# A change to a kernel

A Trainium2 kernel in Tile for eight cores. Each change is traced through the code before it is run; then its result is given, and at the end why.

## The inputs

From the reference program:

~~~python
kernel_name = 'mk_conv_seq_d2_conv_nchw64_dc40f8'
~~~

The reference program's inputs, by name, type and shape, before any split over the cores:

~~~text
x: bfloat16 [4, 64, 80, 80]
L0_conv_mask: bfloat16 [1, 1, 80, 80]
L1_conv_mask: bfloat16 [1, 1, 80, 80]
~~~

## The kernel

This version passes the check below.

~~~python
import numpy as np
import ml_dtypes
import concourse.bass as bass
import concourse.tile as tile
from concourse import mybir
from concourse.libnrt import PhysicalAddress, get_dma_mask_from_physical, logical_to_physical_core_id
from concourse.kernels.custom_comms.operand import DstId, remote_transfer
BF = mybir.dt.bfloat16
F32 = mybir.dt.float32
ACTF = mybir.ActivationFunctionType
ALU = mybir.AluOpType
AX = mybir.AxisListType
ET = mybir.EngineType
PSUM = bass.MemoryType.PSUM
W = 41
M0 = 42
FL = 1888
NT = 13
SC = 10.0
ESC = 1e-4
GRP = [list(range(8))]
CH = [(0, 4), (4, 7), (7, 10), (10, 13)]
XO = M0 + 42
def input_shard_spec():
    return {"x": ("core_a", None, None, None)}
def _tables():
    offs = [dy * W + dx for dy in (-1, 0, 1) for dx in (-1, 0, 1)]
    band = np.zeros((3, 128, 128), np.float32)
    for k in (-1, 0, 1):
        for m in range(128):
            for d in offs:
                r = m + d - 128 * k
                if 0 <= r < 128:
                    band[k + 1, r, m] = 1.0
    valid = np.zeros((128, 14), np.float32)
    for t in range(14):
        for p in range(128):
            y, x = divmod(128 * t + p, W)
            valid[p, t] = 0.0 if (y < 40 and x < 40) else -30000.0
    flags = np.ones((8, 128, 1), np.float32)
    flags[3::4, 70:] = 0.0
    return band, valid, flags
def _route(arm, peers, per):
    ps = arm.pa.phys
    base = arm.logical - arm.logical % 8
    taken, res = 0, []
    for r in peers:
        pd = logical_to_physical_core_id(base + r, arm.node_id_4, trn_type="TRN2")
        free = get_dma_mask_from_physical(ps, pd) & ~taken
        mine = [e for e in range(16) if free >> e & 1][:per]
        assert len(mine) == per, (ps, pd, per)
        m = sum(1 << e for e in mine)
        taken |= m
        res.append((PhysicalAddress.from_phys(pd), m))
    return res
def _engines(arm, src, dst):
    base = arm.logical - arm.logical % 8
    a = logical_to_physical_core_id(base + src, arm.node_id_4, trn_type="TRN2")
    b = logical_to_physical_core_id(base + dst, arm.node_id_4, trn_type="TRN2")
    return bin(get_dma_mask_from_physical(a, b)).count("1")
def kernel(tc, ins, outs):
    nc = tc.nc
    x = ins["x"]
    out = outs[0]
    band_np, valid_np, flags_np = _tables()
    d_id = nc.inline_tensor(np.eye(128).astype(ml_dtypes.bfloat16))
    d_cst = nc.inline_tensor(np.concatenate([valid_np, band_np[0], band_np[1], band_np[2]], axis=1).astype(np.float32))
    d_flag = nc.inline_tensor(flags_np.reshape(8 * 128, 1))
    pid = nc.partition_id()
    q = pid % 4
    with tc.tile_pool(name="const", bufs=1) as cp, \
         tc.tile_pool(name="img", bufs=1) as ip, \
         tc.tile_pool(name="small", bufs=2) as sp, \
         tc.tile_pool(name="pg", bufs=3, space=PSUM) as pg, \
         tc.tile_pool(name="po", bufs=1, space=PSUM) as po, \
         tc.tile_pool(name="pm", bufs=2, space=PSUM) as pm, \
         tc.manual_schedule():
        def rows41(ap, r0, n):
            return ap[:, M0 + W * r0: M0 + W * (r0 + n)].rearrange("p (a b) -> p a b", b=W)
        XX = ip.tile([128, 2, 40, 80], BF, name="XX")
        nc.sync.dma_start(XX[0:64, 0, 0:20], x[0, :, 0:40:2, :])
        nc.scalar.dma_start(XX[0:64, 0, 20:40], x[0, :, 40:80:2, :])
        nc.scalar.preload_act_table_set("natural_log_exp_and_others")
        identB = cp.tile([128, 128], BF, name="identB")
        nc.gpsimd.dma_start(identB[:], d_id[:, :])
        C = cp.tile([128, 398], F32, name="C")
        nc.gpsimd.dma_start(C[:], d_cst[:, :])
        flag = cp.tile([128, 1], F32, name="flag")
        nc.gpsimd.dma_start(flag[:], d_flag[bass.ds(pid * 128, 128), :])
        vbias = C[:, 0:14]
        bandF = [C[:, 14 + 128 * k:142 + 128 * k] for k in range(3)]
        PBs = [[ip.tile([128, FL], BF, name=f"PB{b}{v}") for v in range(2)] for b in range(2)]
        FFs = [ip.tile([128, 4, FL], BF, name=f"FF{b}") for b in range(2)]
        bTs = [ip.tile([128, 14, 2, 128], BF, name=f"bT{b}") for b in range(2)]
        As = [ip.tile([128, 13, 12, 42], BF, name=f"A{b}") for b in range(2)]
        Bs = [ip.tile([128, 14, 462], BF, name=f"B{b}") for b in range(2)]
        Ds = [ip.tile([128, 14, 462], BF, name=f"D{b}") for b in range(2)]
        Rs = [ip.tile([128, 11, 42], BF, name=f"R{b}") for b in range(2)]
        PLs = [ip.tile([128, 2, 451], BF, name=f"PL{b}") for b in range(2)]
        def zero_pb(e, b, v):
            P_ = PBs[b][v]
            e.memset(P_[:, 0:M0 + W], 0.0)
            e.memset(P_[:, M0 + 40 * W:FL], 0.0)
            c = 40 if v == 1 else 0
            e.memset(rows41(P_[:], 1, 39)[:, :, c:c + 1], 0.0)
        def zero_ff(e, b):
            e.memset(FFs[b][64:128, 0, FL - 1:FL], 0.0)
            e.memset(FFs[b][64:128, 1, FL - 41:FL], 0.0)
        zero_pb(nc.vector, 0, 1)
        zero_ff(nc.vector, 0)
        ones32 = cp.tile([128, 32], BF, name="ones32")
        nc.vector.memset(ones32[:], 1.0)
        onesb = cp.tile([128, 128], BF, name="onesb")
        nc.vector.memset(onesb[:], 1.0)
        eighth = cp.tile([128, 1], BF, name="eighth")
        nc.vector.memset(eighth[:], 0.125)
        zero_pb(nc.vector, 1, 1)
        zero_ff(nc.vector, 1)
        zero_pb(nc.gpsimd, 0, 0)
        zero_pb(nc.gpsimd, 1, 0)
        def zero_a(b):
            nc.gpsimd.memset(As[b][:, :, 0, :], 0.0)
            nc.gpsimd.memset(As[b][:, :, 1:12, 0:1], 0.0)
            nc.gpsimd.memset(As[b][:, :, 1:12, 41:42], 0.0)
        def zero_n(b):
            nc.gpsimd.memset(Rs[b][:], 0.0)
            nc.gpsimd.memset(Bs[b][0:41, 0, :], 0.0)
            nc.gpsimd.memset(Bs[b][:, 13, :], 0.0)
            nc.gpsimd.memset(Ds[b][0:1, 0, :], 0.0)
            nc.gpsimd.memset(PLs[b][:], 0.0)
        def dei(eng, b, v, h, r0, n):
            P_ = PBs[b][v]
            eng(rows41(P_[64 * h:64 * h + 64], r0 + h, n)[:, :, (1 - v):(1 - v) + 40], XX[64 * h:64 * h + 64, b, r0:r0 + n, (1 - v):80:2])
        xs = [None, None]
        Zps = [None, None]
        def PF(b, dq):
            FF, PB, bT = FFs[b], PBs[b], bTs[b]
            f = PB[1][0:64]
            dq.dma_start(FF[64:128, 0, 0:FL - 1], PB[1][0:64, 1:FL])
            dq.dma_start(FF[64:128, 1, 0:FL - W], PB[1][0:64, W:FL])
            dq.dma_start(FF[0:64, 2, bass.ds(q * 410 + XO, 451)], PB[1][0:64, bass.ds(q * 410 + XO, 451)])
            nc.gpsimd.tensor_copy(FF[0:64, 1], f)
            C2 = sp.tile([128, 16], F32, name="C2")
            nc.vector.memset(C2[:], 0.0)
            sq = sp.tile([128, 14, 64], F32, name="sq")
            pts = []
            for h in range(2):
                pt = pm.tile([128, 8, 128], BF, name="pt", tag="pm")
                pts.append(pt)
                lo, hi = 7 * h, 7 * h + 7
                for t in range(lo, hi):
                    nc.tensor.transpose(pt[:, t - lo, 0:64], PB[1][0:64, M0 + 128 * t:M0 + 128 * t + 128], identB[0:64, 0:64])
                nc.scalar.activation(sq[:, lo:hi], pt[:, 0:7, 0:64], ACTF.Square)
                if h == 1:
                    nc.vector.tensor_copy(FF[0:64, 0], f)
                yield
            for h in range(2):
                lo, hi = 7 * h, 7 * h + 7
                nc.vector.reduce_sum(C2[:, 1 + lo:1 + hi], sq[:, lo:hi], axis=AX.X)
                nc.scalar.copy(bT[:, lo:hi, 1, 0:64], pts[h][:, 0:7, 0:64])
                yield
            pn = pm.tile([128, 512], F32, name="pn", tag="pm")
            for k in range(3):
                nc.tensor.matmul(pn[:, 0:14], bandF[k], C2[:, k:k + 14], start=(k == 0), stop=(k == 2))
            yield
            n2 = sp.tile([128, 14], F32, name="n2")
            nc.vector.tensor_scalar(n2[:], pn[:, 0:14], ESC * ESC, None, op0=ALU.max)
            y0 = sp.tile([128, 14], F32, name="y0")
            nc.scalar.activation(y0[:], n2[:], ACTF.Ln)
            nc.scalar.activation(y0[:], y0[:], ACTF.Exp, scale=-0.5)
            nc.scalar.copy(FF[0:64, 3], f)
            yield
            ta = sp.tile([128, 14], F32, name="ta")
            nc.vector.scalar_tensor_tensor(ta[:], n2[:], -0.5, y0[:], op0=ALU.mult, op1=ALU.mult)
            nc.vector.tensor_tensor(ta[:], ta[:], y0[:], op=ALU.mult)
            nc.vector.scalar_tensor_tensor(y0[:], ta[:], 1.5, y0[:], op0=ALU.add, op1=ALU.mult)
            xn = sp.tile([128, 14], F32, name="xn")
            nc.vector.tensor_tensor(xn[:], n2[:], y0[:], op=ALU.mult)
            sl = sp.tile([128, 14], F32, name="sl")
            xhl = sp.tile([128, 4, 14], BF, name="xhl")
            nc.vector.tensor_copy(xhl[:, 0], xn[:])
            nc.vector.tensor_copy(xhl[:, 2:4], xn[:].unsqueeze(1).broadcast_to([128, 2, 14]))
            nc.vector.tensor_tensor(xhl[:, 1], xn[:], xhl[:, 0], op=ALU.subtract)
            nc.vector.tensor_scalar(sl[:], y0[:], SC, None, op0=ALU.mult)
            xs[b] = sl
            yield
            xp = pm.tile([56, 1024], BF, name="xp", tag="pm")
            nc.tensor.transpose(xp[:, 0:128], xhl[:].rearrange("p a b -> p (a b)"), identB[:])
            xr = sp.tile([56, 2, 128], BF, name="xr")
            nc.vector.tensor_scalar(xr[:, 1, :], xp[:, 0:128], -1.0, None, op0=ALU.mult)
            nc.vector.tensor_copy(xr[:, 0, :], xp[:, 0:128])
            dq.dma_start(FF[64:67, 3, XO:XO + 1792].rearrange("r (t f) -> r t f", f=128), xr[0:42, 1, :])
            dq.dma_start(FF[64:67, 2, XO:XO + 1792].rearrange("r (t f) -> r t f", f=128), xr[14:56, 0, :])
        def PR(b):
            PB, bT = PBs[b], bTs[b]
            for v in (1, 0):
                p0 = 64 if v else 0
                for h in range(2):
                    pt = pm.tile([128, 8, 128], BF, name="pt", tag="pm")
                    lo, hi = 7 * h, 7 * h + 7
                    for t in range(lo, hi):
                        nc.tensor.transpose(pt[:, t - lo, p0:128], PB[v][p0:128, M0 + 128 * t:M0 + 128 * t + 128], identB[p0:128, p0:128])
                    nc.scalar.copy(bT[:, lo:hi, v, p0:128], pt[:, 0:7, p0:128])
                    yield
        def zsum(b, t0, t1):
            for t in range(t0, t1):
                gq = t % 4
                nc.tensor.matmul(Zps[b][32 * gq:32 * gq + 32, 0:440].rearrange("p (a b) -> p a b", b=40), ones32[:], As[b][:, t, 1:12, 1:41], start=(t < 4), stop=(t >= 9), skip_group_check=True)
        def G(b):
            FF, A = FFs[b], As[b]
            def mv(i, off, K=128):
                a = FF[0:K, i, bass.ds(q * 410 + (M0 + off), 451)]
                return a.rearrange("p (a b) -> p a b", b=W)[:, :, 0:40]
            for t in range(NT):
                P = pg.tile([128, 512], F32, name="P")
                Pv = P[:, 0:440].rearrange("p (a b) -> p a b", b=40)
                for i, dy in enumerate((-1, 0, 1)):
                    off = dy * W - 1
                    nc.tensor.matmul(Pv, FF[:, 0, M0 + 128 * t + off:M0 + 128 * t + off + 128], mv(0, off), start=(i == 0), stop=False)
                yield
                off = -W + 1
                nc.tensor.matmul(Pv, FF[:, 1, M0 + 128 * t + off:M0 + 128 * t + off + 128], mv(1, off), start=False, stop=False)
                nc.tensor.matmul(Pv, FF[0:67, 3, XO + 128 * t:XO + 128 * t + 128], mv(2, 42, 67), start=False, stop=True)
                nc.scalar.activation(A[:, t, 1:12, 1:41], Pv, ACTF.Exp, bias=vbias[:, t:t + 1], scale=xs[b][:, t:t + 1])
                if t == 5:
                    Zps[b] = pg.tile([128, 512], F32, name="Zp", tag="z", bufs=1)
                if t in (5, 9):
                    zsum(b, t - 5, t - 1)
                yield
        def N(b, yq, wq):
            A, B, D, R = As[b], Bs[b], Ds[b], Rs[b]
            zsum(b, 8, 13)
            yield
            Zh = sp.tile([128, 440], BF, name="Zh")
            nc.scalar.copy(Zh[:], Zps[b][:, 0:440])
            yield
            zt = pm.tile([128, 512], F32, name="zt", tag="pm")
            for g in range(4):
                nc.tensor.matmul(zt[0:110, g:g + 1], Zh[:, 110 * g:110 * g + 110], eighth[:], start=True, stop=True)
            rz = sp.tile([110, 4], F32, name="rz")
            nc.vector.tensor_scalar(rz[:], zt[0:110, 0:4], 1e-20, None, op0=ALU.add)
            rc = sp.tile([110, 4], BF, name="rc")
            with nc.allow_low_precision("softmax normaliser in bf16 like the weights"):
                nc.vector.reciprocal(rc[:], rz[:])
            nc.vector.tensor_scalar(rc[:, 3:4], rc[:, 3:4], flag[0:110, 0:1], None, op0=ALU.mult)
            dg = sp.tile([110, 4, 110], BF, name="dg")
            nc.vector.tensor_tensor(dg[:], identB[0:110, 0:110].unsqueeze(1).broadcast_to([110, 4, 110]), rc[:].unsqueeze(2).broadcast_to([110, 4, 110]), op=ALU.mult)
            yield
            Rp = pm.tile([128, 512], F32, name="Rp", tag="pm")
            nc.tensor.matmul(Rp[:, 0:440], onesb[0:110, :], dg[:].rearrange("p a b -> p (a b)"), start=True, stop=True)
            nc.scalar.copy(R[:, :, 1:41], Rp[:, 0:440].rearrange("p (a b) -> p a b", b=40))
            yield
            Af = A[:].rearrange("p t a b -> p t (a b)")
            Rf = R[:].rearrange("p a b -> p (a b)")
            for (t0, t1) in CH:
                nc.vector.tensor_tensor(Af[:, t0:t1, 42:504], Af[:, t0:t1, 42:504], Rf.unsqueeze(1).broadcast_to([128, t1 - t0, 462]), op=ALU.mult)
                nc.sync.dma_start(B[41:128, t0:t1, :], Af[0:87, t0:t1, 0:462])
                yq.dma_start(B[0:41, t0 + 1:t1 + 1, :], Af[87:128, t0:t1, 0:462])
                yield
            for (t0, t1) in CH:
                nc.vector.tensor_tensor(Af[:, t0:t1, 42:504], Af[:, t0:t1, 42:504], B[:, t0:t1, :], op=ALU.add)
                nc.sync.dma_start(D[1:128, t0:t1, 1:462], Af[0:127, t0:t1, 42:503])
                wq.dma_start(D[0:1, t0 + 1:t1 + 1, 1:462], Af[127:128, t0:t1, 42:503])
                if t1 == 13:
                    wq.dma_start(D[1:17, 13, 1:462], B[0:16, 13, 0:461])
                yield
            for (t0, t1) in CH:
                nc.vector.tensor_tensor(Af[:, t0:t1, 43:504], Af[:, t0:t1, 43:504], D[:, t0:t1, 1:462], op=ALU.add)
                if t1 == 13:
                    nc.vector.tensor_tensor(D[0:17, 13, 1:462], D[0:17, 13, 1:462], B[0:17, 13, 1:462], op=ALU.add)
                yield
        def GM(b, O, vs):
            bT, A, D = bTs[b], As[b], Ds[b]
            for t in range(14):
                K = 128 if t < 13 else 17
                T = A[0:K, t, 1:12, :] if t < 13 else D[0:K, 13, :].rearrange("p (a b) -> p a b", b=42)
                for v in vs:
                    nc.tensor.matmul(O[v][:, 0:451].rearrange("p (a b) -> p a b", b=W), bT[0:K, t, v, :], T[:, :, 1:42], start=(t == 0), stop=(t == 13))
                yield
        def newO():
            return [po.tile([128, 512], F32, name=f"O{v}") for v in range(2)]
        def pl_copy(O, PL, v, p0, p1, eng):
            c = 1 - v
            src = O[v][p0:p1, 0:451].rearrange("p (a b) -> p a b", b=W)[:, :, c:c + 40]
            dst = PL[p0:p1, v, :].rearrange("p (a b) -> p a b", b=W)[:, :, c:c + 40]
            if eng is nc.vector:
                eng.tensor_copy(dst, src)
            else:
                eng.copy(dst, src)
        def EX(b):
            PL, PB = PLs[b], PBs[b]
            O = newO()
            with tc.collective(replica_groups=GRP, shared_outs=[PB[0][:], PB[1][:]], sems=3, stream=("x", b)) as cc:
                def send(k, parts):
                    for arm in tc.SwitchCoreId([ET.Pool], n=512):
                        rank = arm.logical % 8
                        g, qq = rank // 4, rank % 4
                        rt = _route(arm, [4 * g + i for i in range(4)] * len(parts), 4 // len(parts))
                        tr = []
                        for i, (v, h) in enumerate(parts):
                            j0 = 1 if (h or qq) else 0
                            j1 = 10 if (qq == 3 and not h) else 11
                            n = W * (j1 - j0)
                            o = M0 + W * (10 * qq + j0)
                            for pa, m in rt[4 * i:4 * i + 4]:
                                tr.append(remote_transfer(dst_ids=[DstId(rid=pa.rid, pnc=pa.pnc)], dma_engine_mask=m, remote_sem=cc.sems[k].sem, src=PL[64 * h:64 * h + 64, v, W * j0:W * j1], dst=PB[v][64 * h:64 * h + 64, o:o + n]))
                        cc.remote_dma_fused(tr)
                    cc.wait_inc(cc.sems[k], 16, acquire=[PB[v][64 * h:64 * h + 64] for v, h in parts])
                yield
                yield from GM(b, O, (1,))
                pl_copy(O, PL, 1, 0, 64, nc.scalar)
                send(0, [(1, 0)])
                yield
                yield from GM(b, O, (0,))
                pl_copy(O, PL, 1, 64, 128, nc.vector)
                pl_copy(O, PL, 0, 0, 128, nc.scalar)
                send(1, [(1, 1)])
                send(2, [(0, 0), (0, 1)])
                yield
        def FIN(b):
            O = newO()
            yield from GM(b, O, (0, 1))
            Y = sp.tile([64, 22, 80], BF, name="Y")
            for v in range(2):
                for h in range(2):
                    src = O[v][64 * h:64 * h + 64, 0:451].rearrange("p (a b) -> p a b", b=W)[:, :, (1 - v):(1 - v) + 40]
                    (nc.scalar.copy if v else nc.vector.tensor_copy)(Y[:, (1 - h):22:2, (1 - v):80:2], src)
            OUT = XX[:].rearrange("p b a c -> p (b a c)")
            with tc.collective(replica_groups=GRP, shared_outs=[XX[:]], sems=1, stream=("f", b)) as cc:
                for arm in tc.SwitchCoreId([ET.Pool], n=512):
                    rank = arm.logical % 8
                    g, qq = rank // 4, rank % 4
                    ((pa, m),) = _route(arm, [0], _engines(arm, rank, 0))
                    lo = 1 if qq == 0 else 2
                    hi = 21 if qq == 3 else 22
                    y0 = 20 * qq - 1 + lo
                    cc.remote_dma_fused([remote_transfer(dst_ids=[DstId(rid=pa.rid, pnc=pa.pnc)], dma_engine_mask=m, remote_sem=cc.sems[0].sem, src=Y[:].rearrange("p a b -> p (a b)")[:, lo * 80:hi * 80], dst=OUT[64 * g:64 * g + 64, y0 * 80:(y0 + hi - lo) * 80])])
                    if rank == 0:
                        cc.wait_inc(cc.sems[0], sum(_engines(arm, r, 0) for r in range(8)), acquire=[XX[:]])
            yield
        def store(b, eng):
            for g in range(2):
                eng.dma_start(out[2 * g + b].rearrange("c a e -> c (a e)"), XX[64 * g:64 * g + 64].rearrange("p b a c -> p (b a c)"))
        def drain(g):
            for _ in g:
                pass
        def step(g, n=1):
            for _ in range(n):
                if next(g, 0) == 0:
                    return
        def weave(main, plan):
            i = 0
            for _ in main:
                for fn in plan.get(i, ()):
                    fn()
                i += 1
            for k in sorted(plan):
                if k >= i:
                    for fn in plan[k]:
                        fn()
        def adv(g, n=1):
            return lambda: step(g, n)
        nc.sync.dma_start(XX[0:64, 1], x[1, :, 0:80:2, :])
        dei(nc.vector.tensor_copy, 0, 1, 0, 0, 20)
        dei(nc.scalar.copy, 0, 1, 0, 20, 20)
        pf0 = PF(0, nc.sync)
        pf1 = PF(1, nc.sync)
        pr0 = PR(0)
        pr1 = PR(1)
        step(pf0, 5)
        dei(nc.vector.tensor_copy, 1, 1, 0, 0, 40)
        step(pf0, 2)
        drain(pf0)
        nc.sync.dma_start(XX[64:128, 0], x[0, :, 1:80:2, :])
        nc.sync.dma_start(XX[64:128, 1], x[1, :, 1:80:2, :])
        zero_a(0)
        step(pf1, 1)
        zero_a(1)
        zero_n(0)
        zero_n(1)
        p = {1: [adv(pf1)], 3: [adv(pf1)], 4: [adv(pf1)],
             5: [lambda: dei(nc.vector.tensor_copy, 0, 1, 1, 0, 40)],
             6: [adv(pf1), lambda: dei(nc.vector.tensor_copy, 0, 0, 0, 0, 40)],
             8: [adv(pf1)], 10: [adv(pf1)], 12: [adv(pf1), lambda: dei(nc.vector.tensor_copy, 0, 0, 1, 0, 40)],
             14: [adv(pr0)], 17: [adv(pr0)], 18: [lambda: dei(nc.vector.tensor_copy, 1, 1, 1, 0, 40)], 20: [adv(pr0)],
             21: [lambda: dei(nc.vector.tensor_copy, 1, 0, 0, 0, 40)], 23: [adv(pr0)], 24: [lambda: dei(nc.vector.tensor_copy, 1, 0, 1, 0, 40)]}
        weave(G(0), p)
        drain(pf1)
        drain(pr0)
        def gplan(n, extra=None):
            p = {2: [adv(n)], 3: [adv(n)], 4: [adv(n)], 6: [adv(n)]}
            for i in range(12):
                p.setdefault(8 + i + i // 3, []).append(adv(n))
            for k, v in (extra or {}).items():
                p.setdefault(k, []).extend(v)
            return p
        n0 = N(0, nc.scalar, nc.gpsimd)
        weave(G(1), gplan(n0, {5: [adv(pr1)], 11: [adv(pr1)], 15: [adv(pr1)], 19: [adv(pr1)]}))
        drain(n0)
        drain(pr1)
        n1 = N(1, nc.scalar, nc.gpsimd)
        pf0 = PF(0, nc.gpsimd)
        ex0 = EX(0)
        step(ex0, 6)
        step(n1)
        step(ex0, 5)
        step(n1)
        step(ex0, 3)
        step(n1)
        step(ex0, 2)
        step(ex0, 4)
        step(n1)
        drain(ex0)
        step(n1)
        step(n1)
        step(pf0)
        step(n1)
        step(pf0)
        step(n1)
        step(pf0, 2)
        step(n1)
        step(pf0)
        step(pf0)
        step(n1)
        step(pf0)
        step(n1)
        drain(pf0)
        step(n1)
        ex1 = EX(1)
        step(n1)
        step(ex1, 5)
        step(n1)
        step(ex1, 3)
        step(n1)
        step(ex1, 3)
        drain(n1)
        drain(ex1)
        pf1 = PF(1, nc.gpsimd)
        pr0 = PR(0)
        pr1 = PR(1)
        weave(G(0), {4: [adv(pf1)], 5: [adv(pf1)], 6: [adv(pf1)], 7: [adv(pf1)], 9: [adv(pf1)], 11: [adv(pf1)], 13: [adv(pf1)], 15: [adv(pf1)],
                     16: [adv(pr0)], 18: [adv(pr0)], 20: [adv(pr0)], 22: [adv(pr0)]})
        drain(pf1)
        drain(pr0)
        n0 = N(0, nc.scalar, nc.gpsimd)
        weave(G(1), gplan(n0, {5: [adv(pr1)], 11: [adv(pr1)], 15: [adv(pr1)], 19: [adv(pr1)]}))
        drain(n0)
        drain(pr1)
        n1 = N(1, nc.scalar, nc.gpsimd)
        f0 = FIN(0)
        step(f0, 3)
        step(n1, 2)
        step(f0, 4)
        step(n1, 2)
        drain(f0)
        step(n1, 6)
        store(0, nc.scalar)
        step(n1, 3)
        f1 = FIN(1)
        step(f1, 4)
        step(n1)
        step(f1, 3)
        step(n1)
        step(f1, 3)
        drain(n1)
        drain(f1)
        store(1, nc.sync)
~~~

## The check

Each version is built for the chip and then run in the instruction-level simulator with its race detector on. The run must end, and the outputs must be finite and agree with the reference within bounds. A version can fail by a data race, a semaphore race, a deadlock, NaN or inf, wrong values, a read of memory that it has not written, or a refusal by the build. The simulator fills memory that was never written with NaN and refuses most reads of bytes that still belong to an earlier tile. Tile gives a tile its slot at its first write; tiles of one tag take their slots in the order in which the code first writes them, while other ready work may be reordered; a deadlock over slots is found when the kernel is built. The race detector takes semaphore waits and drains, with what follows from them, as order. Queue order serves between TensorE's matmuls and transposes, except in the row-tile case below; on another engine it does not order a compute instruction's write after an earlier compute instruction's read, whatever the distance. It also counts as data races, when nothing orders them, two engines on one PSUM bank and 32-partition quadrant, reads included; two matmuls from different row tiles of one tiling mode into one bank and quadrant; and two Pool instructions in which different Q7 cores both read or both write the same 16 partitions, the cores being counted from each operand's start partition. A wait on an engine's compute instruction covers its earlier compute instructions. Most reads of SBUF or PSUM bytes last written under another tensor's name are refused, padding included.

## Change 1, to the kernel above

~~~diff
--- before.py
+++ after.py
@@ -19,7 +19,8 @@
 SC = 10.0
 ESC = 1e-4
 GRP = [list(range(8))]
-CH = [(0, 4), (4, 7), (7, 10), (10, 13)]
+CH = [(0, 7), (7, 13)]
+SEG = [(0, 6), (6, 11)]
 XO = M0 + 42
 def input_shard_spec():
     return {"x": ("core_a", None, None, None)}
@@ -38,7 +39,7 @@
             y, x = divmod(128 * t + p, W)
             valid[p, t] = 0.0 if (y < 40 and x < 40) else -30000.0
     flags = np.ones((8, 128, 1), np.float32)
-    flags[3::4, 70:] = 0.0
+    flags[3::4, 60:] = 0.0
     return band, valid, flags
 def _route(arm, peers, per):
     ps = arm.pa.phys
@@ -78,6 +79,7 @@
         def rows41(ap, r0, n):
             return ap[:, M0 + W * r0: M0 + W * (r0 + n)].rearrange("p (a b) -> p a b", b=W)
         XX = ip.tile([128, 2, 40, 80], BF, name="XX")
+        YO = [XX, ip.tile([128, 2, 40, 80], BF, name="XX2")]
         nc.sync.dma_start(XX[0:64, 0, 0:20], x[0, :, 0:40:2, :])
         nc.scalar.dma_start(XX[0:64, 0, 20:40], x[0, :, 40:80:2, :])
         nc.scalar.preload_act_table_set("natural_log_exp_and_others")
@@ -202,18 +204,22 @@
                         nc.tensor.transpose(pt[:, t - lo, p0:128], PB[v][p0:128, M0 + 128 * t:M0 + 128 * t + 128], identB[p0:128, p0:128])
                     nc.scalar.copy(bT[:, lo:hi, v, p0:128], pt[:, 0:7, p0:128])
                     yield
-        def zsum(b, t0, t1):
+        def zsum(b, s_, t0, t1):
+            r0, r1 = SEG[s_]
+            n = 40 * (r1 - r0)
             for t in range(t0, t1):
                 gq = t % 4
-                nc.tensor.matmul(Zps[b][32 * gq:32 * gq + 32, 0:440].rearrange("p (a b) -> p a b", b=40), ones32[:], As[b][:, t, 1:12, 1:41], start=(t < 4), stop=(t >= 9), skip_group_check=True)
-        def G(b):
+                nc.tensor.matmul(Zps[b][32 * gq:32 * gq + 32, 0:n].rearrange("p (a b) -> p a b", b=40), ones32[:], As[b][:, t, 1 + r0:1 + r1, 1:41], start=(t < 4), stop=(t >= 9), skip_group_check=True)
+        def G(b, s_):
             FF, A = FFs[b], As[b]
+            r0, r1 = SEG[s_]
+            nr = r1 - r0
             def mv(i, off, K=128):
-                a = FF[0:K, i, bass.ds(q * 410 + (M0 + off), 451)]
+                a = FF[0:K, i, bass.ds(q * 410 + (M0 + off + W * r0), W * nr)]
                 return a.rearrange("p (a b) -> p a b", b=W)[:, :, 0:40]
             for t in range(NT):
                 P = pg.tile([128, 512], F32, name="P")
-                Pv = P[:, 0:440].rearrange("p (a b) -> p a b", b=40)
+                Pv = P[:, 0:40 * nr].rearrange("p (a b) -> p a b", b=40)
                 for i, dy in enumerate((-1, 0, 1)):
                     off = dy * W - 1
                     nc.tensor.matmul(Pv, FF[:, 0, M0 + 128 * t + off:M0 + 128 * t + off + 128], mv(0, off), start=(i == 0), stop=False)
@@ -221,68 +227,79 @@
                 off = -W + 1
                 nc.tensor.matmul(Pv, FF[:, 1, M0 + 128 * t + off:M0 + 128 * t + off + 128], mv(1, off), start=False, stop=False)
                 nc.tensor.matmul(Pv, FF[0:67, 3, XO + 128 * t:XO + 128 * t + 128], mv(2, 42, 67), start=False, stop=True)
-                nc.scalar.activation(A[:, t, 1:12, 1:41], Pv, ACTF.Exp, bias=vbias[:, t:t + 1], scale=xs[b][:, t:t + 1])
-                if t == 5:
+                nc.scalar.activation(A[:, t, 1 + r0:1 + r1, 1:41], Pv, ACTF.Exp, bias=vbias[:, t:t + 1], scale=xs[b][:, t:t + 1])
+                if t == 6:
                     Zps[b] = pg.tile([128, 512], F32, name="Zp", tag="z", bufs=1)
-                if t in (5, 9):
-                    zsum(b, t - 5, t - 1)
-                yield
-        def N(b, yq, wq):
+                if t in (6, 10):
+                    zsum(b, s_, t - 6, t - 2)
+                yield
+        def N(b, s_, yq, wq, mq=None):
             A, B, D, R = As[b], Bs[b], Ds[b], Rs[b]
-            zsum(b, 8, 13)
-            yield
-            Zh = sp.tile([128, 440], BF, name="Zh")
-            nc.scalar.copy(Zh[:], Zps[b][:, 0:440])
+            mq = mq or nc.sync
+            r0, r1 = SEG[s_]
+            nr = r1 - r0
+            w = 20 * nr
+            zsum(b, s_, 8, 13)
+            yield
+            Zh = sp.tile([128, 2 * w], BF, name=f"Zh{s_}")
+            nc.scalar.copy(Zh[:], Zps[b][:, 0:2 * w])
             yield
             zt = pm.tile([128, 512], F32, name="zt", tag="pm")
-            for g in range(4):
-                nc.tensor.matmul(zt[0:110, g:g + 1], Zh[:, 110 * g:110 * g + 110], eighth[:], start=True, stop=True)
-            rz = sp.tile([110, 4], F32, name="rz")
-            nc.vector.tensor_scalar(rz[:], zt[0:110, 0:4], 1e-20, None, op0=ALU.add)
-            rc = sp.tile([110, 4], BF, name="rc")
+            for g in range(2):
+                nc.tensor.matmul(zt[0:w, g:g + 1], Zh[:, w * g:w * g + w], eighth[:], start=True, stop=True)
+            rz = sp.tile([w, 2], F32, name=f"rz{s_}")
+            nc.vector.tensor_scalar(rz[:], zt[0:w, 0:2], 1e-20, None, op0=ALU.add)
+            rc = sp.tile([w, 2], BF, name=f"rc{s_}")
             with nc.allow_low_precision("softmax normaliser in bf16 like the weights"):
                 nc.vector.reciprocal(rc[:], rz[:])
-            nc.vector.tensor_scalar(rc[:, 3:4], rc[:, 3:4], flag[0:110, 0:1], None, op0=ALU.mult)
-            dg = sp.tile([110, 4, 110], BF, name="dg")
-            nc.vector.tensor_tensor(dg[:], identB[0:110, 0:110].unsqueeze(1).broadcast_to([110, 4, 110]), rc[:].unsqueeze(2).broadcast_to([110, 4, 110]), op=ALU.mult)
+            if r1 == 11:
+                nc.vector.tensor_scalar(rc[:, 1:2], rc[:, 1:2], flag[0:w, 0:1], None, op0=ALU.mult)
+            dg = sp.tile([w, 2, w], BF, name=f"dg{s_}")
+            nc.vector.tensor_tensor(dg[:], identB[0:w, 0:w].unsqueeze(1).broadcast_to([w, 2, w]), rc[:].unsqueeze(2).broadcast_to([w, 2, w]), op=ALU.mult)
             yield
             Rp = pm.tile([128, 512], F32, name="Rp", tag="pm")
-            nc.tensor.matmul(Rp[:, 0:440], onesb[0:110, :], dg[:].rearrange("p a b -> p (a b)"), start=True, stop=True)
-            nc.scalar.copy(R[:, :, 1:41], Rp[:, 0:440].rearrange("p (a b) -> p a b", b=40))
+            nc.tensor.matmul(Rp[:, 0:2 * w], onesb[0:w, :], dg[:].rearrange("p a b -> p (a b)"), start=True, stop=True)
+            nc.scalar.copy(R[:, r0:r1, 1:41], Rp[:, 0:2 * w].rearrange("p (a b) -> p a b", b=40))
             yield
             Af = A[:].rearrange("p t a b -> p t (a b)")
             Rf = R[:].rearrange("p a b -> p (a b)")
+            a0, a1 = 42 * (1 + r0), 42 * (1 + r1)
+            d0, d1 = 42 * r0, 42 * r1
+            y0 = 0 if r0 == 0 else 42 * (r0 + 1)
+            y1 = 42 * (r1 + 1) if r1 < 11 else 462
             for (t0, t1) in CH:
-                nc.vector.tensor_tensor(Af[:, t0:t1, 42:504], Af[:, t0:t1, 42:504], Rf.unsqueeze(1).broadcast_to([128, t1 - t0, 462]), op=ALU.mult)
-                nc.sync.dma_start(B[41:128, t0:t1, :], Af[0:87, t0:t1, 0:462])
-                yq.dma_start(B[0:41, t0 + 1:t1 + 1, :], Af[87:128, t0:t1, 0:462])
+                nc.vector.tensor_tensor(Af[:, t0:t1, a0:a1], Af[:, t0:t1, a0:a1], Rf[:, d0:d1].unsqueeze(1).broadcast_to([128, t1 - t0, d1 - d0]), op=ALU.mult)
+                mq.dma_start(B[41:128, t0:t1, y0:y1], Af[0:87, t0:t1, y0:y1])
+                yq.dma_start(B[0:41, t0 + 1:t1 + 1, y0:y1], Af[87:128, t0:t1, y0:y1])
                 yield
             for (t0, t1) in CH:
-                nc.vector.tensor_tensor(Af[:, t0:t1, 42:504], Af[:, t0:t1, 42:504], B[:, t0:t1, :], op=ALU.add)
-                nc.sync.dma_start(D[1:128, t0:t1, 1:462], Af[0:127, t0:t1, 42:503])
-                wq.dma_start(D[0:1, t0 + 1:t1 + 1, 1:462], Af[127:128, t0:t1, 42:503])
+                nc.vector.tensor_tensor(Af[:, t0:t1, a0:a1], Af[:, t0:t1, a0:a1], B[:, t0:t1, d0:d1], op=ALU.add)
+                mq.dma_start(D[1:128, t0:t1, d0 + 1:d1], Af[0:127, t0:t1, a0:a1 - 1])
+                wq.dma_start(D[0:1, t0 + 1:t1 + 1, d0 + 1:d1], Af[127:128, t0:t1, a0:a1 - 1])
                 if t1 == 13:
-                    wq.dma_start(D[1:17, 13, 1:462], B[0:16, 13, 0:461])
+                    wq.dma_start(D[1:17, 13, d0 + 1:d1], B[0:16, 13, d0:d1 - 1])
                 yield
             for (t0, t1) in CH:
-                nc.vector.tensor_tensor(Af[:, t0:t1, 43:504], Af[:, t0:t1, 43:504], D[:, t0:t1, 1:462], op=ALU.add)
+                nc.vector.tensor_tensor(Af[:, t0:t1, a0 + 1:a1], Af[:, t0:t1, a0 + 1:a1], D[:, t0:t1, d0 + 1:d1], op=ALU.add)
                 if t1 == 13:
-                    nc.vector.tensor_tensor(D[0:17, 13, 1:462], D[0:17, 13, 1:462], B[0:17, 13, 1:462], op=ALU.add)
-                yield
-        def GM(b, O, vs):
+                    nc.vector.tensor_tensor(D[0:17, 13, d0 + 1:d1], D[0:17, 13, d0 + 1:d1], B[0:17, 13, d0 + 1:d1], op=ALU.add)
+                yield
+        def GM(b, s_, O, vs):
             bT, A, D = bTs[b], As[b], Ds[b]
+            r0, r1 = SEG[s_]
             for t in range(14):
                 K = 128 if t < 13 else 17
                 T = A[0:K, t, 1:12, :] if t < 13 else D[0:K, 13, :].rearrange("p (a b) -> p a b", b=42)
                 for v in vs:
-                    nc.tensor.matmul(O[v][:, 0:451].rearrange("p (a b) -> p a b", b=W), bT[0:K, t, v, :], T[:, :, 1:42], start=(t == 0), stop=(t == 13))
+                    nc.tensor.matmul(O[v][:, W * r0:W * r1].rearrange("p (a b) -> p a b", b=W), bT[0:K, t, v, :], T[:, r0:r1, 1:42], start=(t == 0), stop=(t == 13))
                 yield
         def newO():
             return [po.tile([128, 512], F32, name=f"O{v}") for v in range(2)]
-        def pl_copy(O, PL, v, p0, p1, eng):
+        def pl_copy(O, PL, v, s_, p0, p1, eng):
             c = 1 - v
-            src = O[v][p0:p1, 0:451].rearrange("p (a b) -> p a b", b=W)[:, :, c:c + 40]
-            dst = PL[p0:p1, v, :].rearrange("p (a b) -> p a b", b=W)[:, :, c:c + 40]
+            r0, r1 = SEG[s_]
+            src = O[v][p0:p1, W * r0:W * r1].rearrange("p (a b) -> p a b", b=W)[:, :, c:c + 40]
+            dst = PL[p0:p1, v, W * r0:W * r1].rearrange("p (a b) -> p a b", b=W)[:, :, c:c + 40]
             if eng is nc.vector:
                 eng.tensor_copy(dst, src)
             else:
@@ -291,56 +308,74 @@
             PL, PB = PLs[b], PBs[b]
             O = newO()
             with tc.collective(replica_groups=GRP, shared_outs=[PB[0][:], PB[1][:]], sems=3, stream=("x", b)) as cc:
-                def send(k, parts):
+                def send(k, s_, parts):
+                    r0, r1 = SEG[s_]
+                    per = 4 // len(parts)
                     for arm in tc.SwitchCoreId([ET.Pool], n=512):
                         rank = arm.logical % 8
                         g, qq = rank // 4, rank % 4
-                        rt = _route(arm, [4 * g + i for i in range(4)] * len(parts), 4 // len(parts))
+                        rt = _route(arm, [4 * g + i for i in range(4)] * len(parts), per)
                         tr = []
                         for i, (v, h) in enumerate(parts):
-                            j0 = 1 if (h or qq) else 0
-                            j1 = 10 if (qq == 3 and not h) else 11
+                            j0 = max(r0, 1 if (h or qq) else 0)
+                            j1 = min(r1, 10 if (qq == 3 and not h) else 11)
                             n = W * (j1 - j0)
                             o = M0 + W * (10 * qq + j0)
                             for pa, m in rt[4 * i:4 * i + 4]:
                                 tr.append(remote_transfer(dst_ids=[DstId(rid=pa.rid, pnc=pa.pnc)], dma_engine_mask=m, remote_sem=cc.sems[k].sem, src=PL[64 * h:64 * h + 64, v, W * j0:W * j1], dst=PB[v][64 * h:64 * h + 64, o:o + n]))
                         cc.remote_dma_fused(tr)
-                    cc.wait_inc(cc.sems[k], 16, acquire=[PB[v][64 * h:64 * h + 64] for v, h in parts])
-                yield
-                yield from GM(b, O, (1,))
-                pl_copy(O, PL, 1, 0, 64, nc.scalar)
-                send(0, [(1, 0)])
-                yield
-                yield from GM(b, O, (0,))
-                pl_copy(O, PL, 1, 64, 128, nc.vector)
-                pl_copy(O, PL, 0, 0, 128, nc.scalar)
-                send(1, [(1, 1)])
-                send(2, [(0, 0), (0, 1)])
+                    return 4 * len(parts) * per
+                yield
+                yield from GM(b, 0, O, (1, 0))
+                pl_copy(O, PL, 1, 0, 0, 128, nc.scalar)
+                pl_copy(O, PL, 0, 0, 0, 128, nc.vector)
+                n0 = send(0, 0, [(1, 0), (1, 1), (0, 0), (0, 1)])
+                yield
+                yield from GM(b, 1, O, (1,))
+                pl_copy(O, PL, 1, 1, 0, 64, nc.scalar)
+                n1 = send(1, 1, [(1, 0)])
+                yield
+                yield from GM(b, 1, O, (0,))
+                pl_copy(O, PL, 1, 1, 64, 128, nc.vector)
+                pl_copy(O, PL, 0, 1, 0, 128, nc.scalar)
+                cc.wait_inc(cc.sems[0], n0, acquire=[PB[v][64 * h:64 * h + 64] for v, h in [(1, 0), (1, 1), (0, 0), (0, 1)]])
+                cc.wait_inc(cc.sems[1], n1, acquire=[PB[1][0:64]])
+                n2 = send(2, 1, [(1, 1), (0, 0), (0, 1)])
+                cc.wait_inc(cc.sems[2], n2, acquire=[PB[v][64 * h:64 * h + 64] for v, h in [(1, 1), (0, 0), (0, 1)]])
                 yield
         def FIN(b):
             O = newO()
-            yield from GM(b, O, (0, 1))
             Y = sp.tile([64, 22, 80], BF, name="Y")
-            for v in range(2):
-                for h in range(2):
-                    src = O[v][64 * h:64 * h + 64, 0:451].rearrange("p (a b) -> p a b", b=W)[:, :, (1 - v):(1 - v) + 40]
-                    (nc.scalar.copy if v else nc.vector.tensor_copy)(Y[:, (1 - h):22:2, (1 - v):80:2], src)
-            OUT = XX[:].rearrange("p b a c -> p (b a c)")
-            with tc.collective(replica_groups=GRP, shared_outs=[XX[:]], sems=1, stream=("f", b)) as cc:
-                for arm in tc.SwitchCoreId([ET.Pool], n=512):
-                    rank = arm.logical % 8
-                    g, qq = rank // 4, rank % 4
-                    ((pa, m),) = _route(arm, [0], _engines(arm, rank, 0))
-                    lo = 1 if qq == 0 else 2
-                    hi = 21 if qq == 3 else 22
-                    y0 = 20 * qq - 1 + lo
-                    cc.remote_dma_fused([remote_transfer(dst_ids=[DstId(rid=pa.rid, pnc=pa.pnc)], dma_engine_mask=m, remote_sem=cc.sems[0].sem, src=Y[:].rearrange("p a b -> p (a b)")[:, lo * 80:hi * 80], dst=OUT[64 * g:64 * g + 64, y0 * 80:(y0 + hi - lo) * 80])])
-                    if rank == 0:
-                        cc.wait_inc(cc.sems[0], sum(_engines(arm, r, 0) for r in range(8)), acquire=[XX[:]])
-            yield
+            OUT = YO[b][:].rearrange("p b a c -> p (b a c)")
+            def ycopy(s_):
+                r0, r1 = SEG[s_]
+                for v in range(2):
+                    for h in range(2):
+                        src = O[v][64 * h:64 * h + 64, W * r0:W * r1].rearrange("p (a b) -> p a b", b=W)[:, :, (1 - v):(1 - v) + 40]
+                        (nc.scalar.copy if v else nc.vector.tensor_copy)(Y[:, 2 * r0 + (1 - h):2 * r1:2, (1 - v):80:2], src)
+            with tc.collective(replica_groups=GRP, shared_outs=[YO[b][:]], sems=2, stream=("f", b)) as cc:
+                def send(s_):
+                    r0, r1 = SEG[s_]
+                    for arm in tc.SwitchCoreId([ET.Pool], n=512):
+                        rank = arm.logical % 8
+                        g, qq = rank // 4, rank % 4
+                        ((pa, m),) = _route(arm, [0], _engines(arm, rank, 0))
+                        lo = max(2 * r0, 1 if qq == 0 else 2)
+                        hi = min(2 * r1, 21 if qq == 3 else 22)
+                        y0 = 20 * qq - 1 + lo
+                        cc.remote_dma_fused([remote_transfer(dst_ids=[DstId(rid=pa.rid, pnc=pa.pnc)], dma_engine_mask=m, remote_sem=cc.sems[s_].sem, src=Y[:].rearrange("p a b -> p (a b)")[:, lo * 80:hi * 80], dst=OUT[64 * g:64 * g + 64, y0 * 80:(y0 + hi - lo) * 80])])
+                        if rank == 0 and s_ == 1:
+                            for k in range(2):
+                                cc.wait_inc(cc.sems[k], sum(_engines(arm, r, 0) for r in range(8)), acquire=[YO[b][:]])
+                yield
+                for s_ in range(2):
+                    yield from GM(b, s_, O, (0, 1))
+                    ycopy(s_)
+                    send(s_)
+                    yield
         def store(b, eng):
             for g in range(2):
-                eng.dma_start(out[2 * g + b].rearrange("c a e -> c (a e)"), XX[64 * g:64 * g + 64].rearrange("p b a c -> p (b a c)"))
+                eng.dma_start(out[2 * g + b].rearrange("c a e -> c (a e)"), YO[b][64 * g:64 * g + 64].rearrange("p b a c -> p (b a c)"))
         def drain(g):
             for _ in g:
                 pass
@@ -384,84 +419,110 @@
              8: [adv(pf1)], 10: [adv(pf1)], 12: [adv(pf1), lambda: dei(nc.vector.tensor_copy, 0, 0, 1, 0, 40)],
              14: [adv(pr0)], 17: [adv(pr0)], 18: [lambda: dei(nc.vector.tensor_copy, 1, 1, 1, 0, 40)], 20: [adv(pr0)],
              21: [lambda: dei(nc.vector.tensor_copy, 1, 0, 0, 0, 40)], 23: [adv(pr0)], 24: [lambda: dei(nc.vector.tensor_copy, 1, 0, 1, 0, 40)]}
-        weave(G(0), p)
+        weave(G(0, 0), p)
         drain(pf1)
+        NSTEP = [1, 3, 5, 8, 12, 15, 27, 30, 44, 47]
+        def put(p, base, steps, fn):
+            for o in steps:
+                p.setdefault(base + o, []).append(fn)
+        def stream(segs, p):
+            i = 0
+            for gen in segs:
+                for _ in gen:
+                    for fn in p.pop(i, ()):
+                        fn()
+                    i += 1
+            for k in sorted(p):
+                for fn in p.pop(k):
+                    fn()
+        def chain(*gs):
+            for g in gs:
+                yield from g
+        def layer(b0_extra, b1_extra, nxt):
+            pass
+        S = nc.sync
+        P_ = nc.gpsimd
+        n00, n01 = N(0, 0, S, P_), N(0, 1, S, P_)
+        n10, n11 = N(1, 0, S, P_), N(1, 1, nc.scalar, nc.scalar)
+        ex0 = EX(0)
+        p = {}
+        put(p, 0, NSTEP, adv(n00))
+        put(p, 26, NSTEP, adv(n01))
+        put(p, 52, NSTEP, adv(n10))
+        put(p, 6, [0], adv(pr0))
+        put(p, 8, [0], adv(pr0))
+        put(p, 14, [0, 4], adv(pr0))
+        put(p, 33, [0, 4, 8, 12], adv(pr1))
+        put(p, 52, [0], adv(ex0, 16))
+        put(p, 3, [0], lambda: nc.gpsimd.memset(YO[1][:], 0.0))
+        stream([G(0, 1), G(1, 0), G(1, 1)], {k: v for k, v in p.items() if k < 78})
+        drain(n01)
         drain(pr0)
-        def gplan(n, extra=None):
-            p = {2: [adv(n)], 3: [adv(n)], 4: [adv(n)], 6: [adv(n)]}
-            for i in range(12):
-                p.setdefault(8 + i + i // 3, []).append(adv(n))
-            for k, v in (extra or {}).items():
-                p.setdefault(k, []).extend(v)
-            return p
-        n0 = N(0, nc.scalar, nc.gpsimd)
-        weave(G(1), gplan(n0, {5: [adv(pr1)], 11: [adv(pr1)], 15: [adv(pr1)], 19: [adv(pr1)]}))
-        drain(n0)
         drain(pr1)
-        n1 = N(1, nc.scalar, nc.gpsimd)
         pf0 = PF(0, nc.gpsimd)
-        ex0 = EX(0)
-        step(ex0, 6)
-        step(n1)
+        ex1 = EX(1)
+        step(n11, 1)
+        step(ex0, 4)
+        step(n11, 1)
+        step(ex0, 2)
+        step(n11, 1)
+        step(ex0, 4)
+        step(n11, 1)
         step(ex0, 5)
-        step(n1)
-        step(ex0, 3)
-        step(n1)
-        step(ex0, 2)
-        step(ex0, 4)
-        step(n1)
+        step(n11, 2)
+        drain(n10)
         drain(ex0)
-        step(n1)
-        step(n1)
+        step(ex1, 3)
         step(pf0)
-        step(n1)
+        step(ex1, 2)
         step(pf0)
-        step(n1)
+        step(ex1, 2)
+        step(n11)
+        step(ex1, 2)
+        step(pf0)
+        step(n11)
+        step(ex1, 2)
+        step(pf0)
+        step(ex1, 2)
         step(pf0, 2)
-        step(n1)
-        step(pf0)
-        step(pf0)
-        step(n1)
-        step(pf0)
-        step(n1)
+        step(ex1, 3)
         drain(pf0)
-        step(n1)
-        ex1 = EX(1)
-        step(n1)
-        step(ex1, 5)
-        step(n1)
-        step(ex1, 3)
-        step(n1)
-        step(ex1, 3)
-        drain(n1)
+        drain(n11)
+        step(ex1, 15)
         drain(ex1)
         pf1 = PF(1, nc.gpsimd)
         pr0 = PR(0)
         pr1 = PR(1)
-        weave(G(0), {4: [adv(pf1)], 5: [adv(pf1)], 6: [adv(pf1)], 7: [adv(pf1)], 9: [adv(pf1)], 11: [adv(pf1)], 13: [adv(pf1)], 15: [adv(pf1)],
-                     16: [adv(pr0)], 18: [adv(pr0)], 20: [adv(pr0)], 22: [adv(pr0)]})
-        drain(pf1)
-        drain(pr0)
-        n0 = N(0, nc.scalar, nc.gpsimd)
-        weave(G(1), gplan(n0, {5: [adv(pr1)], 11: [adv(pr1)], 15: [adv(pr1)], 19: [adv(pr1)]}))
-        drain(n0)
+        p = {}
+        put(p, 4, [0, 1, 2, 3, 5, 7, 9, 11], adv(pf1))
+        put(p, 18, [0, 2, 4, 6], adv(pr0))
+        n00, n01 = N(0, 0, S, P_), N(0, 1, S, P_)
+        n10, n11 = N(1, 0, S, P_), N(1, 1, nc.scalar, P_)
+        put(p, 26, NSTEP, adv(n00))
+        put(p, 52, NSTEP, adv(n01))
+        put(p, 78, NSTEP, adv(n10))
+        put(p, 59, [0, 4, 8, 12], adv(pr1))
+        f0 = FIN(0)
+        put(p, 78, [0], adv(f0, 16))
+        stream([G(0, 0), G(0, 1), G(1, 0), G(1, 1)], {k: v for k, v in p.items() if k < 104})
+        drain(n01)
         drain(pr1)
-        n1 = N(1, nc.scalar, nc.gpsimd)
-        f0 = FIN(0)
+        step(n11, 1)
+        step(f0, 4)
+        step(n11, 1)
+        step(f0, 2)
+        step(n11, 1)
+        step(f0, 2)
+        step(n11, 1)
         step(f0, 3)
-        step(n1, 2)
-        step(f0, 4)
-        step(n1, 2)
+        step(n11, 2)
+        drain(n10)
         drain(f0)
-        step(n1, 6)
+        f1 = FIN(1)
+        step(n11, 1)
+        step(f1, 8)
+        step(n11, 1)
+        drain(n11)
+        drain(f1)
         store(0, nc.scalar)
-        step(n1, 3)
-        f1 = FIN(1)
-        step(f1, 4)
-        step(n1)
-        step(f1, 3)
-        step(n1)
-        step(f1, 3)
-        drain(n1)
-        drain(f1)
         store(1, nc.sync)
~~~

### Trace

1. The hunks, in order.
- `CH` becomes two chunks (7 and 6 tiles); `SEG` cuts the 11 query rows into 0..5 and 6..10; `flags` zero from 60.
- `YO` adds `XX2`, 12800 B per partition.
- `zsum`, `G` take a segment: PSUM `P`, `Zp`, rows of `A`; the Zp points move to t = 6 and 10.
- `N` takes a segment and a queue `mq`: `Zh`, `rz`, `rc`, `dg` get tags per segment; column ranges of `A`, `B`, `D`, `R` are cut.
- `GM`, `pl_copy`: columns `W*r0:W*r1` of `O`.
- `EX`: three sends over other parts, the waits moved to the end.
- `FIN`: two sends, two semaphores, destination `YO[b]`; `store` reads `YO[b]`.
- Schedule: `stream`/`put` replace `gplan`; `YO[1]` is memset on Pool.

2. Space. Per partition: XX and XX2 25600, constants about 2200, PB 15104, FF 30208, bT 14336, A 26208, B and D 51744, R 1848, PL 3608, and the small pool about 9.9 KB twice. That is about 191 KB against some 208 KiB usable (the Trainium skill, SBUF page). PSUM: `pg` 3 plus `z` 1, `po` 2, `pm` 2, eight banks. Fits.

3. Normaliser. For segment 0, nr = 6, w = 120; for segment 1, w = 100; both are legal partition counts. `Zh[:, w*g:w*g+w]` covers 240 and 200 columns, all written by `zsum` in four quadrants. Is the flag at the right place? Segment 1, g = 1 begins at global position 240+100 = 340; row 10 begins at 400, so p = 60. `flags[3::4, 60:]` agrees, and `rc[:, 1:2]` is that half.
`zsum` calls cover t 0..3, 4..7, 8..12; `start=(t < 4)` opens each quadrant once and t = 9..12 closes quadrants 1, 2, 3, 0.

4. Does a new `Zp` replace one that `N` still needs? It is created at t = 6, stream index 13 of a G. `n00` runs its last zsum and the Zh copy at 1 and 3, in G(0,1). `n01` does so at 27 and 29, and G(1,0) makes its Zp at 39. `n10` does so at 53 and 55, with G(1,1)'s Zp at 65. Layer two has the same offsets. Each old Zp is finished with before the next is written, so the one-slot tag cannot cycle.

5. Row border of the first shift. Segment 0: a = 42:294, d = 0:252, y = 0:294. Segment 1: a = 294:504, d = 252:462, y = 294:462. Segment 1's add reads `B[..., 252:462]`, so columns 252:294 (A row 6) come from segment 0's copy. Must that copy be multiplied but not yet added? The multiply and copy loop of segment 0 precedes its add loop, so it is. Are these copies issued before segment 1's add? `n00` does them at 12 and 15, while `n01`'s adds come at 53 and 56; `n10` does them at 64 and 67, before `n11` begins. Columns 294:462 are copied after segment 1's own multiply. The values match the uncut version.

6. Second shift. Segment 0 writes `D[..., 1:252]`, segment 1 `D[..., 253:462]`. Column 252 is then never written except in partition 0, tile 0. Is it read? The adds use 1:252 and 253:462. `GM` on t = 13 takes `T[:, r0:r1, 1:42]`, and column 252 is row 6, column 0, which that skips. The D-plus-B add on tile 13 skips it too. No unwritten byte is read.
In layer two the padding columns of A return to zero because the multiply uses the zero columns 0 and 41 of `R`.

7. `GM` in one bank twice. GM(b,1) starts with `start=True`, which clears the bits of the whole bank, not its data (the Trainium skill, PSUM page). Segment 0's group has ended, so its 246 columns stay intact. `pl_copy` and `ycopy` of segment 0 share the bank with the next matmuls; Tile orders same-bank accesses of two engines within a tensor. Scalar and Vector copy from different `O[v]` banks.

8. Is each N complete before its GM? EX(0) has 16 steps at index 52: open, 14 GM, send 0. `n00` finishes at 47. Segment 1 of `ex0` follows `drain(n01)`. `drain(n10)` precedes the first `ex1` step; its steps 3+2+2+2+2+2+3 = 16 end at send 0, and `drain(n11)` precedes the rest. In layer two `n00` ends at 73 and `f0` starts at 78; `n01` is drained before the rest of `f0`, `n10` before `f1`, and `n11` before segment 1 of `f1`, whose steps there reach at most 8. Every order holds.

9. Slots of `pm`. PF holds two `pt` tiles from its first step to its fourth, so any other allocation between would cycle. Layer-two `pf0` starts after `n11` has taken six steps, and `n11` takes `zt` and `Rp` at its third and fourth. `n10` is past its own, and EX uses `po` only. Layer-two `pf1` runs at 4..15, `pr0` from 18. No cycle. `pr0` is already spent in the first weave, so its later advances are empty. `po` is handed over only after a drain.

10. EX transfers. Rows: segment 0 sends j0 = 0 or 1 to 6, segment 1 sends 6 to 10 or 11; together they are the old range. Counts: four parts with per = 1 give 4·4·1 = 16, one part gives 4·1·4 = 16, three parts give 4·3·1 = 12. Four senders of the group each raise the semaphore once per engine, so the waits are met exactly. Both sends 0 and 1 precede any wait, so no core withholds what a peer needs.
Can `_route` run out? It needs 16 or 12 distinct engines, at most as many as before, but taken in another order; the masks are not printed, so this remains open.
The wait on `sems[0]` acquires whole PB halves while segment 1 may still be landing. The next local reads of PB[0] are in `pf0`, after `drain(ex0)` and its third wait; `pf1` follows `drain(ex1)`. How `acquire` is modelled is not printed.
Source overwrite: `PL` segment 1 copies touch columns 246:451 while send 0 reads 0:246; after send 1 the copies touch other partitions or the other `v`.

11. FIN. Segment 0 copies Y rows 0..11 and sends lo..12; segment 1 copies 12..21 and sends 12..21 or 22. `ycopy` shapes are 6 and 5 rows on both sides. Rank 0 waits both semaphores for the sum of the engines, after both sends. `XX2` is entirely written by `nc.gpsimd.memset(YO[1][:], 0.0)`, long before `f1` opens, so each core's store reads written bytes. XX's last local reads are the early `dei` copies, and `store(0)` follows `drain(f0)`.

12. Operands: Pool touches only SBUF (the memset); new DMAs keep partitions in dim 0; dynamic reads of FF end within the old 451-column window since W·r0 + W·nr ≤ 451.

13. No certain fault is left. The riskiest new access is segment 1's read of `B[..., 252:294]`, closed by segment 0's `y1 = 42 * (r1 + 1)` and its copy before its add. The residual risk is engine routing with one engine per transfer and the overlapping acquires. The forecast is a pass.

Verdict before the run: it passes the check (chance of passing: 75 in 100).

### Result

The version passed the check.

## Why change 1 passed

A near version read memory that it had not written, or went out of bounds:

~~~text
concourse.bass_interp.WorkerFailure: Worker process crashed during simulation: 2 (exit code 1), 3 (exit code 1), 4 (exit code 1), 5 (exit code 1), 6 (exit code 1), 7 (exit code 1), 8 (exit code 1)
Worker 2 raised RuntimeError: Attempt to read data for sbuf tensor XX2_125 (id: 7) accessed memory that's uninitialized
(The other workers' errors are in this exception's `raised`, and on stderr.)
~~~

From that version to this one:

~~~diff
--- before.py
+++ after.py
@@ -455,4 +455,5 @@
         put(p, 33, [0, 4, 8, 12], adv(pr1))
         put(p, 52, [0], adv(ex0, 16))
+        put(p, 3, [0], lambda: nc.gpsimd.memset(YO[1][:], 0.0))
         stream([G(0, 1), G(1, 0), G(1, 1)], {k: v for k, v in p.items() if k < 78})
         drain(n01)
~~~

`store` now reads `YO[b]`, and `YO[1]` is the new tile `XX2`. Every core runs the store, but `_route(arm, [0], ...)` sends `Y` only to rank 0. On the other seven cores, one line alone writes `XX2`: `nc.gpsimd.memset(YO[1][:], 0.0)`, put at stream index 3 of the first layer, long before `f1`. The near version differs in that line alone. Its message names `sbuf tensor XX2_125` as uninitialized and lists workers 2 to 8, seven of eight; the missing worker is likely rank 0, whose 80 image rows (21 + 20 + 20 + 19 from the four quarters) arrive for both groups.

`YO[0]` needs no fill, since it is `XX`, which the loads of `x` write on all 128 partitions of every core. That also protected the earlier kernel, whose `store` read `XX` for both images.

The rule is in the check's text and the message: a store's read of SBUF memory never written is refused. On the seven cores the bytes are only a filler.

The cuts hold as well: segment 0 fills `B` through column 293 (`0:294`) before its own add, and segment 1's add reads from 252.

On a chip. No chip run of this version is shown, and a pass in the simulator leaves that open.

The trace in hindsight. The forecast was right. Step 11 decided it: it named the memset and "each core's store reads written bytes". Step 13 ranked the read of `B[..., 252:294]` as riskiest, while the near version broke at `XX2`.
Step 7 is false: "Scalar and Vector copy from different `O[v]` banks". In `EX` both engines read both banks. For segment 1 of `O[1]`, Scalar takes partitions 0:64 and Vector 64:128, which are different quadrants; across segments the matmuls of `GM(b, 1, ...)` come between.
Step 9's "any other allocation between would cycle" is too strong: `pts[1]` is first written in the second step of `PF` and `pts[0]` is last read in the third, so both `pm` slots are held only from the second step to the third. Its finding of no cycle stands.
Step 10 left the engine masks and the overlapping acquires open; the pass settles both for the simulator. Its "so no core withholds" needs no order of sends and waits: `cc.wait_inc` by default only declares a count and holds no engine.

To carry over. When a collective's destination moves to a new tile that every core later stores but only one core receives, check that the other cores write all of that tile under its own name first.
